# Causal masking of the query-row score maxima moved from TensorE to a fused VectorE masked reduction

A Trainium2 kernel in raw Bass, reviewed for correctness before it was run.

## The reference

~~~python
import numpy as np
import jax
import jax.numpy as jnp
def _softmax(x, axis=-1):
    return jax.nn.softmax(x, axis=axis)
def _gelu(x):
    return jax.nn.gelu(x, approximate=True)
def _silu(x):
    return jax.nn.silu(x)
def _sigmoid(x):
    return jax.nn.sigmoid(x)
def _layernorm(x, axis=-1, eps=1e-05):
    m = jnp.mean(x, axis=axis, keepdims=True)
    v = jnp.var(x, axis=axis, keepdims=True)
    return (x - m) / jnp.sqrt(v + eps)
def _scatter_add(tgt, idx, src, axis=0):
    return tgt.at[idx].add(src)
def _segment_sum(src, seg, n):
    return jax.ops.segment_sum(src, seg, n)
kernel_name = 'mk_seq_preln_d2_jaxref_r8_e3ba84'
def setup_inputs(seed: int=0):
    np.random.seed(seed)
    _w = jnp.asarray
    def _L0_attn_setup():
        import jax, jax.numpy as jnp
        import numpy as np
        FEATS = 128
        HEAD = 16
        HEAD_DIM = FEATS // HEAD
        EPS = 1e-12
        def _l2norm(t):
            n = jnp.sqrt(jnp.sum(t * t, axis=-1, keepdims=True))
            return t / jnp.maximum(n, EPS)
        key = jax.random.key(seed)
        ks = jax.random.split(key, 10)
        s = 0.02
        inp = {'x': jax.random.normal(ks[0], (4, 256, FEATS), dtype=jnp.float32), 'Wq': jax.random.normal(ks[1], (FEATS, FEATS), dtype=jnp.float32) * s, 'bq': jnp.zeros((FEATS,), dtype=jnp.float32), 'Wk': jax.random.normal(ks[2], (FEATS, FEATS), dtype=jnp.float32) * s, 'bk': jnp.zeros((FEATS,), dtype=jnp.float32), 'Wv': jax.random.normal(ks[3], (FEATS, FEATS), dtype=jnp.float32) * s, 'bv': jnp.zeros((FEATS,), dtype=jnp.float32), 'Wo': jax.random.normal(ks[4], (FEATS, FEATS), dtype=jnp.float32) * s, 'bo': jnp.zeros((FEATS,), dtype=jnp.float32), 'm': jnp.full((HEAD,), 0.5, dtype=jnp.float32)}
        return inp
    _L0_attn_in = _L0_attn_setup()
    def _L0_ffn_setup():
        import jax, jax.numpy as jnp
        import numpy as np
        DIM = 128
        INTER = 128
        N_EXPERTS = 8
        TOPK = 2
        N_SHARED = 2
        key = jax.random.key(seed)
        ks = jax.random.split(key, 10)
        s = 0.02
        return {'x': jax.random.normal(ks[0], (4, 256, DIM), dtype=jnp.float32), 'gate_w': jax.random.normal(ks[1], (N_EXPERTS, DIM), dtype=jnp.float32) * s, 'gate_bias': jax.random.normal(ks[2], (N_EXPERTS,), dtype=jnp.float32) * s, 'w1': jax.random.normal(ks[3], (N_EXPERTS, INTER, DIM), dtype=jnp.float32) * s, 'w3': jax.random.normal(ks[4], (N_EXPERTS, INTER, DIM), dtype=jnp.float32) * s, 'w2': jax.random.normal(ks[5], (N_EXPERTS, DIM, INTER), dtype=jnp.float32) * s, 'sw1': jax.random.normal(ks[6], (N_SHARED * INTER, DIM), dtype=jnp.float32) * s, 'sw3': jax.random.normal(ks[7], (N_SHARED * INTER, DIM), dtype=jnp.float32) * s, 'sw2': jax.random.normal(ks[8], (DIM, N_SHARED * INTER), dtype=jnp.float32) * s}
    _L0_ffn_in = _L0_ffn_setup()
    def _L1_attn_setup():
        import jax, jax.numpy as jnp
        import numpy as np
        EMBED_DIM = 128
        NUM_HEADS = 16
        HEAD_DIM = EMBED_DIM // NUM_HEADS
        WINDOW_SIZE = 32
        SCALE = 1.0 / np.sqrt(HEAD_DIM)
        def _band_mask(T):
            i = jnp.arange(T)[:, None]
            j = jnp.arange(T)[None, :]
            full = j > i
            band = full & (j >= i - (WINDOW_SIZE - 1))
            return band
        key = jax.random.key(seed)
        kx, kq, kk, kv, ko = jax.random.split(key, 5)
        B, T, C = (2, 256, EMBED_DIM)
        x = jax.random.normal(kx, (B, T, C), dtype=jnp.float32)
        s = 1.0 / np.sqrt(C)
        Wq = jax.random.uniform(kq, (C, C), dtype=jnp.float32, minval=-s, maxval=s)
        Wk = jax.random.uniform(kk, (C, C), dtype=jnp.float32, minval=-s, maxval=s)
        Wv = jax.random.uniform(kv, (C, C), dtype=jnp.float32, minval=-s, maxval=s)
        Wo = jax.random.uniform(ko, (C, C), dtype=jnp.float32, minval=-s, maxval=s)
        return {'x': x, 'Wq': Wq, 'Wk': Wk, 'Wv': Wv, 'Wo': Wo}
    _L1_attn_in = _L1_attn_setup()
    def _L1_ffn_setup():
        import jax, jax.numpy as jnp
        import numpy as np
        import math
        B, L, D = (4, 512, 128)
        F = 512
        E = 16
        CAP_FACTOR = 1.0
        EPS = 1e-05
        key = jax.random.key(seed)
        ks = jax.random.split(key, 8)
        std = 0.02
        return {'x': jax.random.normal(ks[0], (B, L, D), dtype=jnp.float32), 'norm_weight': jnp.ones((D,), dtype=jnp.float32), 'router_weight': jax.random.normal(ks[1], (E, D), dtype=jnp.float32) * std, 'router_bias': jnp.zeros((E,), dtype=jnp.float32), 'fc1_weight': jax.random.normal(ks[2], (E, F, D), dtype=jnp.float32) * std, 'fc1_bias': jnp.zeros((E, F), dtype=jnp.float32), 'fc2_weight': jax.random.normal(ks[3], (E, D, F), dtype=jnp.float32) * std, 'fc2_bias': jnp.zeros((E, D), dtype=jnp.float32)}
    _L1_ffn_in = _L1_ffn_setup()
    _d = {'L0_attn_x': _L0_attn_in['x'], 'L0_attn_Wq': _L0_attn_in['Wq'], 'L0_attn_bq': _L0_attn_in['bq'], 'L0_attn_Wk': _L0_attn_in['Wk'], 'L0_attn_bk': _L0_attn_in['bk'], 'L0_attn_Wv': _L0_attn_in['Wv'], 'L0_attn_bv': _L0_attn_in['bv'], 'L0_attn_Wo': _L0_attn_in['Wo'], 'L0_attn_bo': _L0_attn_in['bo'], 'L0_attn_m': _L0_attn_in['m'], 'L0_ffn_gate_w': _L0_ffn_in['gate_w'], 'L0_ffn_gate_bias': _L0_ffn_in['gate_bias'], 'L0_ffn_w1': _L0_ffn_in['w1'], 'L0_ffn_w3': _L0_ffn_in['w3'], 'L0_ffn_w2': _L0_ffn_in['w2'], 'L0_ffn_sw1': _L0_ffn_in['sw1'], 'L0_ffn_sw3': _L0_ffn_in['sw3'], 'L0_ffn_sw2': _L0_ffn_in['sw2'], 'L1_attn_Wq': _L1_attn_in['Wq'], 'L1_attn_Wk': _L1_attn_in['Wk'], 'L1_attn_Wv': _L1_attn_in['Wv'], 'L1_attn_Wo': _L1_attn_in['Wo'], 'L1_ffn_norm_weight': _L1_ffn_in['norm_weight'], 'L1_ffn_router_weight': _L1_ffn_in['router_weight'], 'L1_ffn_router_bias': _L1_ffn_in['router_bias'], 'L1_ffn_fc1_weight': _L1_ffn_in['fc1_weight'], 'L1_ffn_fc1_bias': _L1_ffn_in['fc1_bias'], 'L1_ffn_fc2_weight': _L1_ffn_in['fc2_weight'], 'L1_ffn_fc2_bias': _L1_ffn_in['fc2_bias']}
    _x0 = _d['L0_attn_x']
    _d['L0_attn_x'] = jax.random.normal(jax.random.fold_in(jax.random.key(seed), 1), (16, 512, 128), dtype=_x0.dtype)
    del _x0
    return _d
def reference(L0_attn_x, L0_attn_Wq, L0_attn_bq, L0_attn_Wk, L0_attn_bk, L0_attn_Wv, L0_attn_bv, L0_attn_Wo, L0_attn_bo, L0_attn_m, L0_ffn_gate_w, L0_ffn_gate_bias, L0_ffn_w1, L0_ffn_w3, L0_ffn_w2, L0_ffn_sw1, L0_ffn_sw3, L0_ffn_sw2, L1_attn_Wq, L1_attn_Wk, L1_attn_Wv, L1_attn_Wo, L1_ffn_norm_weight, L1_ffn_router_weight, L1_ffn_router_bias, L1_ffn_fc1_weight, L1_ffn_fc1_bias, L1_ffn_fc2_weight, L1_ffn_fc2_bias):
    def _L0_attn_ref(x, Wq, bq, Wk, bk, Wv, bv, Wo, bo, m):
        import jax, jax.numpy as jnp
        import numpy as np
        FEATS = 128
        HEAD = 16
        HEAD_DIM = FEATS // HEAD
        EPS = 1e-12
        def _l2norm(t):
            n = jnp.sqrt(jnp.sum(t * t, axis=-1, keepdims=True))
            return t / jnp.maximum(n, EPS)
        b, n, f = x.shape
        def proj(W, bias):
            y = x @ W + bias
            return y.reshape(b, n, HEAD, HEAD_DIM).transpose(0, 2, 1, 3)
        q = _l2norm(proj(Wq, bq))
        k = _l2norm(proj(Wk, bk))
        v = proj(Wv, bv)
        sim = jnp.einsum('bhid,bhjd->bhij', q, k)
        sigma_m = jax.nn.sigmoid(m).reshape(1, HEAD, 1, 1)
        scaling = jnp.asarray(n, dtype=x.dtype) ** sigma_m
        attn = sim / scaling
        out = jnp.einsum('bhij,bhjd->bhid', attn, v)
        out = out.transpose(0, 2, 1, 3).reshape(b, n, f)
        return out @ Wo + bo
    def _L0_ffn_ref(x, gate_w, gate_bias, w1, w3, w2, sw1, sw3, sw2):
        import jax, jax.numpy as jnp
        import numpy as np
        DIM = 128
        INTER = 128
        N_EXPERTS = 8
        TOPK = 2
        N_SHARED = 2
        shape = x.shape
        xt = x.reshape(-1, shape[-1])
        scores = jax.nn.softmax((xt @ gate_w.T).astype(jnp.float32), axis=-1)
        _, idx = jax.lax.top_k(scores + gate_bias, TOPK)
        weights = jnp.take_along_axis(scores, idx, axis=1).astype(x.dtype)
        y = jnp.zeros_like(xt)
        for e in range(N_EXPERTS):
            gate_e = jnp.sum(jnp.where(idx == e, weights, 0.0), axis=1)
            h = jax.nn.silu(xt @ w1[e].T) * (xt @ w3[e].T)
            y = y + gate_e[:, None] * (h @ w2[e].T)
        z = jax.nn.silu(xt @ sw1.T) * (xt @ sw3.T) @ sw2.T
        return (y + z).reshape(shape)
    def _L1_attn_ref(x, Wq, Wk, Wv, Wo):
        import jax, jax.numpy as jnp
        import numpy as np
        EMBED_DIM = 128
        NUM_HEADS = 16
        HEAD_DIM = EMBED_DIM // NUM_HEADS
        WINDOW_SIZE = 32
        SCALE = 1.0 / np.sqrt(HEAD_DIM)
        def _band_mask(T):
            i = jnp.arange(T)[:, None]
            j = jnp.arange(T)[None, :]
            full = j > i
            band = full & (j >= i - (WINDOW_SIZE - 1))
            return band
        B, T, C = x.shape
        H, D = (NUM_HEADS, HEAD_DIM)
        q = jnp.einsum('btc,oc->bto', x, Wq).reshape(B, T, H, D)
        k = jnp.einsum('btc,oc->bto', x, Wk).reshape(B, T, H, D)
        v = jnp.einsum('btc,oc->bto', x, Wv).reshape(B, T, H, D)
        att = jnp.einsum('bqhd,bkhd->bhqk', q, k) * SCALE
        mask = _band_mask(T)
        att = jnp.where(mask[None, None, :, :], -jnp.inf, att)
        att = jax.nn.softmax(att, axis=-1)
        out = jnp.einsum('bhqk,bkhd->bqhd', att, v).reshape(B, T, C)
        return jnp.einsum('btc,oc->bto', out, Wo)
    def _L1_ffn_ref(x, norm_weight, router_weight, router_bias, fc1_weight, fc1_bias, fc2_weight, fc2_bias):
        import jax, jax.numpy as jnp
        import numpy as np
        import math
        B, L, D = (4, 512, 128)
        F = 512
        E = 16
        CAP_FACTOR = 1.0
        EPS = 1e-05
        b, l, d = x.shape
        n_tokens = b * l
        n_experts = router_weight.shape[0]
        capacity = max(1, math.ceil(CAP_FACTOR * n_tokens / n_experts))
        top_k = min(capacity, n_tokens)
        xf = x.reshape(n_tokens, d)
        rms = jnp.sqrt(jnp.mean(xf * xf, axis=-1, keepdims=True) + EPS)
        xn = xf / rms * norm_weight
        logits = xn @ router_weight.T + router_bias
        probs = jax.nn.softmax(logits, axis=-1)
        _, idx = jax.lax.top_k(logits.T, top_k)
        xe = xn[idx]
        h = jnp.einsum('ecd,efd->ecf', xe, fc1_weight) + fc1_bias[:, None, :]
        h = jax.nn.gelu(h, approximate=False)
        y = jnp.einsum('ecf,edf->ecd', h, fc2_weight) + fc2_bias[:, None, :]
        gates = jnp.take_along_axis(probs.T, idx, axis=1)
        flat_idx = idx.reshape(-1)
        contrib = (y * gates[:, :, None]).reshape(-1, d)
        output = jnp.zeros((n_tokens, d), dtype=x.dtype).at[flat_idx].add(contrib)
        gate_sums = jnp.zeros((n_tokens, 1), dtype=x.dtype).at[flat_idx].add(gates.reshape(-1, 1))
        assigned = gate_sums > 0
        output = jnp.where(assigned, output / jnp.where(assigned, gate_sums, 1.0), output)
        return output.reshape(b, l, d)
    x = L0_attn_x
    x = x + _L0_attn_ref(_layernorm(x, axis=-1), L0_attn_Wq, L0_attn_bq, L0_attn_Wk, L0_attn_bk, L0_attn_Wv, L0_attn_bv, L0_attn_Wo, L0_attn_bo, L0_attn_m)
    x = x + _L0_ffn_ref(_layernorm(x, axis=-1), L0_ffn_gate_w, L0_ffn_gate_bias, L0_ffn_w1, L0_ffn_w3, L0_ffn_w2, L0_ffn_sw1, L0_ffn_sw3, L0_ffn_sw2)
    x = x + _L1_attn_ref(_layernorm(x, axis=-1), L1_attn_Wq, L1_attn_Wk, L1_attn_Wv, L1_attn_Wo)
    x = x + _L1_ffn_ref(_layernorm(x, axis=-1), L1_ffn_norm_weight, L1_ffn_router_weight, L1_ffn_router_bias, L1_ffn_fc1_weight, L1_ffn_fc1_bias, L1_ffn_fc2_weight, L1_ffn_fc2_bias)
    return x
_drawn_inputs = setup_inputs
def setup_inputs(seed=0):
    import zlib
    import numpy as np
    out = dict(_drawn_inputs(seed))
    spreads = {'L0_attn_bq': (0.0, 0.414),
     'L0_attn_bk': (0.0, 0.1),
     'L0_attn_bv': (0.0, 0.1),
     'L0_attn_bo': (0.0, 0.1),
     'L0_attn_m': (0.5, 0.6),
     'L1_ffn_norm_weight': (1.0, 0.6),
     'L1_ffn_router_bias': (0.0, 2.0),
     'L1_ffn_fc1_bias': (0.0, 0.465),
     'L1_ffn_fc2_bias': (0.0, 0.304)}
    factors = {'L0_ffn_gate_w': 8.0,
     'L0_ffn_gate_bias': 8.0,
     'L0_ffn_w1': 8.0,
     'L0_ffn_w3': 8.0,
     'L0_ffn_w2': 8.0,
     'L0_ffn_sw1': 4.682,
     'L0_ffn_sw3': 4.79,
     'L0_ffn_sw2': 4.686,
     'L1_attn_Wq': 3.133,
     'L1_attn_Wk': 3.044,
     'L1_ffn_fc1_weight': 3.35}
    for name, (base, spread) in spreads.items():
        noise = np.random.default_rng([zlib.crc32(name.encode()), seed]).standard_normal(out[name].shape)
        drawn = base * np.exp(spread * noise) if base else spread * noise
        out[name] = jnp.asarray(drawn.astype(out[name].dtype))
    for name, factor in factors.items():
        out[name] = (out[name] * factor).astype(out[name].dtype)
    return out
~~~

## The kernel before

This version passed the check below.

Parts that the change does not touch are left out, as marked.

~~~python
import numpy as np
import concourse.bass as bass
import concourse.mybir as mybir
from contextlib import ExitStack
F32, BF16, F16, I32, I16 = mybir.dt.float32, mybir.dt.bfloat16, mybir.dt.float16, mybir.dt.int32, mybir.dt.int16
ALU = mybir.AluOpType
ACT = mybir.ActivationFunctionType
X = mybir.AxisListType.X
P = 128
BATCH, SEQ, D = 16, 512, 128
Q = SEQ // P
TOK = BATCH * SEQ
TILES = TOK // P
HEADS, HD = 16, 8
E0, TOPK, SHARED = 8, 2, 2
U0 = E0 + SHARED
E1, FF = 16, 512
CAP = TOK // E1
FC = FF // P
CC = CAP // P
EPS = 1e-5
L2_EPS_SQ = 1e-24
SCALE = float(1.0 / np.sqrt(HD))
MASKED = -1.0e38
PARTS = 3
QK_ROWS = PARTS * PARTS * HD
MX_ROW = QK_ROWS
K_ROWS = QK_ROWS + PARTS
FILLS = HEADS // 2 * 5
ROW = D + E1
CROW = D + 4
GJ = TILES // 8
def build_kernel(nc, a, out):
    ctx = ExitStack()
    with ctx:
        def sb(name, shape, dt=F32):
            return ctx.enter_context(nc.sbuf_tensor(name, shape, dt))
        early = ExitStack()
        def sb1(name, shape, dt=F32):
            return early.enter_context(nc.sbuf_tensor(name, shape, dt))
        def sem(name):
            return ctx.enter_context(nc.semaphore(name))
        qk_parts = nc.dram_tensor("qk_parts", (BATCH, 2, PARTS, P, SEQ), BF16, kind="Internal").ap()
        xn_rows = nc.dram_tensor("xn_rows", (TOK, ROW), F32, kind="Internal").ap()
        sum_rows = nc.dram_tensor("sum_rows", (TOK, CROW), F32, kind="Internal").ap()
        lists = nc.dram_tensor("lists", (E1, CAP), I32, kind="Internal").ap()
        fa = [ctx.enter_context(nc.psum_tensor(f"fa{i}", [P, 512], F32)) for i in range(3)]
        facc = ctx.enter_context(nc.psum_tensor("facc", [P, 512], F32))
        ba = [ctx.enter_context(nc.psum_tensor(f"ba{i}", [P, 512], F32)) for i in range(3)]
        bo = ctx.enter_context(nc.psum_tensor("bo", [P, 512], F32))
        ident = sb("ident", [P, P])
        zrow = sb("zrow", [P, CROW])
        identb = sb("identb", [P, P], BF16)
        mask_q = sb("mask_q", [P, P], BF16)
        mask_k = sb("mask_k", [P, P], BF16)
        pick = sb("pick", [P, E0, P], BF16)
        blockdiag = sb("blockdiag", [P, HEADS, HD])
        below = sb("below", [P, E0, E0])
        same_e = sb("same_e", [P, P])
        earlier_e = sb("earlier_e", [P, P])
        mhalf = sb("mhalf", [P, P])
        pcol = sb("pcol", [P, 1])
        tcol = sb("tcol", [P, 8, GJ])
        own4 = sb("own4", [P, 4])
        x3 = sb("x3", [P, TILES, D])
        logits_flat = sb("logits", [P, TILES, E1])
        w_kvq = sb1("w_kvq", [P, 3 * D])
        b_kvq = sb1("b_kvq", [P, 3 * D])
        w_o0 = sb1("w_o0", [P, D])
        b_o0 = sb1("b_o0", [P, D])
        m_b = sb1("m_b", [P, HEADS])
        inv_scaling = sb1("inv_scaling", [P, HEADS])
        kv_scale = sb1("kv_scale", [P, HEADS, HD])
        gate_w = sb1("gate_w", [P, E0])
        gate_b = sb1("gate_b", [P, E0])
        w1 = sb1("w1", [P, U0, P])
        w3 = sb1("w3", [P, U0, P])
        w2 = sb1("w2", [P, U0, P])
        w_q1 = sb1("w_q1", [P, D])
        w_k1 = sb1("w_k1", [P, D])
        w_v1 = sb1("w_v1", [P, D])
        w_o1 = sb1("w_o1", [P, D])
        norm_w = sb1("norm_w", [P, D])
        router_w = sb1("router_w", [P, E1])
        router_b = sb1("router_b", [P, E1])
        xin = sb1("xin", [P, Q, D])
        xres = sb1("xres", [P, Q, D])
# ... lines 88 to 94 left out
        f_n = sb1("f_n", [P, Q, D])
        f_nT = sb1("f_nT", [P, SEQ])
        kvq = sb1("kvq", [P, Q, 3 * D])
        sq = sb1("sq", [P, Q, 2 * D])
        qnT = sb1("qnT", [P, SEQ])
        kvm = sb1("kvm", [P, P])
        kvo = sb1("kvo", [P, P])
# ... lines 102 to 112 left out
        gparts = sb1("gparts", [P, Q, PARTS, E0], BF16)
        gT = sb1("gT", [P, SEQ], BF16)
        sil = sb1("sil", [P, 2, SEQ])
        th = sb1("th", [P, 2, SEQ])
        gb = sb1("gb", [P, 2, SEQ])
        hh = sb1("hh", [P, 2, SEQ])
        yT = sb1("yT", [P, SEQ])
        b_st = sb1("b_st", [P, Q, 6])
        b_mv = sb1("b_mv", [P, Q, 2])
        b_ve = sb1("b_ve", [P, Q])
        b_rs = sb1("b_rs", [P, Q])
        b_n = sb1("b_n", [P, Q, D])
        b_nT = sb1("b_nT", [P, SEQ])
        qkp = sb1("qkp", [P, 2, PARTS, SEQ], BF16)
        qkr = sb1("qkr", [P, 2, SEQ])
        vp = sb1("vp", [P, Q, HEADS, 32])
        QT = sb1("QT", [P, HEADS, SEQ], BF16)
        KT = sb1("KT", [P, HEADS, SEQ], BF16)
        nm = sb1("nm", [P, Q, HEADS])
        nmr = sb1("nmr", [P, Q, HEADS])
        nmp = sb1("nmp", [P, 2, Q, PARTS, HEADS // 2], BF16)
        nmT = sb1("nmT", [PARTS * HEADS // 2, 2, SEQ], BF16)
        probs = sb1("probs", [P, 3, 5, SEQ])
        oT = sb1("oT", [P, SEQ])
        rden = sb1("rden", [P, Q, 4])
        ao = sb1("ao", [P, Q, D])
# ... lines 139 to 143 left out
        W = TOK // 8
# ... lines 145 to 149 left out
        def sb2(name, shape, dt=F32):
            return choice.enter_context(nc.sbuf_tensor(name, shape, dt))
# ... lines 152 to 154 left out
        def sb3(name, shape, dt=F32):
            return search.enter_context(nc.sbuf_tensor(name, shape, dt))
# ... lines 157 to 172 left out
        LT = sb3("LT", [P, W])
# ... lines 174 to 209 left out
        S = {n: sem(n) for n in names}
        block = ctx.enter_context(nc.Block())
        FW, EW, BW = 16 * 11, 16 * 3, 16 * 7
        def apart(eng):
            eng.nop(nofuse=True)
        def bcast_rows(v, n):
            return v.rearrange("(o n) -> o n", o=1)[0].partition_broadcast(P)
        first, beside = 3, [4] * (U0 - 2) + [3, 2]
        assert first + sum(beside) == FILLS
# ... lines 219 to 237 left out
        def _(sp):
# ... lines 239 to 264 left out
            def back_dmas(b, half):
# ... lines 266 to 271 left out
                for i in range(PARTS):
                    for j in range(PARTS):
                        r = (i * PARTS + j) * HD
                        for t, w, part in ((QT, 0, i), (KT, 1, j)):
                            sp.dma_start(t[r:r + HD, heads], qk_parts[b, w, part].rearrange("(h d) t -> d h t", d=HD)[:, heads])\
                              .then_inc(S[f"s_qk{half}"], 16)
            def max_dmas(b, half):
# ... lines 279 to 281 left out
                for c in range(PARTS):
                    sp.dma_start(QT[MX_ROW + c:MX_ROW + c + 1, half * n:(half + 1) * n], nmT[c * n:(c + 1) * n, half, :])\
                      .then_inc(S[f"s_mx{half}"], 16)
            def row_dmas(b):
                sp.wait_ge(S["s_prob"], b + 1)
                apart(sp)
                sp.dma_start(xn_rows[bass.ts(b, SEQ)].rearrange("(q p) c -> p q c", p=P), row[:]).then_inc(S["s_rowd"], 16)
            def load_x(b):
                sp.wait_ge(S["s_lnf"], b)
# ... lines 291 to 325 left out
                sp.dma_start(fc1[k][:], a["L1_ffn_fc1_weight"][:, e]).then_inc(S[f"s_fw{k}"], 16)
                sp.dma_start(fc2[k][:], a["L1_ffn_fc2_weight"][:, e]).then_inc(S[f"s_fw{k}"], 16)
                sp.dma_start(fb2[k][:], a["L1_ffn_fc2_bias"][e].partition_broadcast(P)).then_inc(S[f"s_fw{k}"], 16)
            weights(0, 0)
            weights(1, 1)
            with sp.Fori(1, E1 // 2) as i:
                for k in range(2):
                    sp.wait_ge(S["s_ys"], 2 * i + k - 1)
                    apart(sp)
                    weights(2 * i + k, k)
            sp.wait_ge(S["s_sc"], 16 * CC * E1)
            n = TILES // 4
            rows = sum_rows.rearrange("(t p) c -> p t c", p=P)
            for k in range(4):
                sp.dma_start(sums[:, k * n:(k + 1) * n], rows[:, k * n:(k + 1) * n]).then_inc(S[f"s_sum{k}"], 16)
            for k in range(4):
                sp.wait_ge(S["s_fin"], k + 1)
                sp.wait_ge(S["s_finp"], k + 1)
                sp.dma_start(out.rearrange("b (q p) d -> p (b q) d", p=P)[:, k * n:(k + 1) * n], x3[:, k * n:(k + 1) * n]).then_inc(S["s_out"], 16)
            sp.wait_ge(S["s_out"], 64)
        @block.gpsimd
        def _(pool):
            c = [1]
            def const(ins):
                c[0] += 1
                ins.then_inc(S["s_cst"], 1)
                pool.wait_ge(S["s_cst"], c[0])
            pool.memset(zrow[:], 0.0).then_inc(S["s_cst"], 1)
            pool.wait_ge(S["s_cst"], 1)
            for t in (ident, identb):
                const(pool.memset(t[:], 0.0))
                const(pool.affine_select(t[:], t[:], [[-1, P]], ALU.not_equal, 1.0, base=0, channel_multiplier=1))
            const(pool.memset(mask_q[:], 0.0))
            const(pool.affine_select(mask_q[:], mask_q[:], [[-1, P]], ALU.is_ge, MASKED, base=0, channel_multiplier=1))
            const(pool.memset(mask_k[:], 0.0))
            const(pool.affine_select(mask_k[:], mask_k[:], [[1, P]], ALU.is_ge, MASKED, base=0, channel_multiplier=-1))
            const(pool.memset(pick[:], 0.0))
            for part in range(PARTS):
                const(pool.affine_select(pick[:], pick[:], [[-1, E0], [0, P]], ALU.not_equal, 1.0, base=-E0 * part, channel_multiplier=1))
            const(pool.memset(blockdiag[:], 1.0))
            const(pool.affine_select(blockdiag[:], blockdiag[:], [[-HD, HEADS], [0, HD]], ALU.is_ge, 0.0, base=0, channel_multiplier=1))
            const(pool.affine_select(blockdiag[:], blockdiag[:], [[HD, HEADS], [0, HD]], ALU.is_ge, 0.0, base=HD - 1, channel_multiplier=-1))
            const(pool.memset(below[:], 1.0))
            const(pool.affine_select(below[:], below[:], [[1, E0], [-1, E0]], ALU.is_ge, 0.0, base=-1, channel_multiplier=0))
            const(pool.iota(pcol[:], [[1, 1]], base=0, channel_multiplier=1, allow_small_or_imprecise_dtypes=True))
            const(pool.iota(tcol[:], [[1, 8], [8, GJ]], base=0, channel_multiplier=0, allow_small_or_imprecise_dtypes=True))
            const(pool.memset(mhalf[:], -0.5))
            pool.memset(gT[:], 0.0).then_inc(S["s_one"], 1)
            def power(dst, src, ready, done, count):
                pool.wait_ge(S[ready], count)
                pool.tensor_tensor(dst, src, mhalf[:, 0:src.shape[-1]], ALU.pow).then_inc(S[done], 1)
            def gated(f, e):
                pool.wait_ge(S["s_t"], E0 * f + e + 1)
                pool.wait_ge(S["s_gbc"], E0 * f + e + 1)
                pool.wait_ge(S["s_ym"], U0 * f + max(e - 1, 0))
                pool.tensor_tensor(hh[:, e % 2], th[:, e % 2], gb[:, e % 2], ALU.mult).then_inc(S["s_h"], 1)
            def x_phase(f, b, t, g):
                for e in range(U0):
                    if t is not None and e == 5:
                        power(b_rs[:], b_ve[:], "s_vart", "s_rst", 2 * t + 1)
                    if g is not None and e == 3:
                        power(f_rs[:, 0:Q], f_ve[:, 0:Q], "s_varf", "s_rsf", 2 * g + 1)
                    if g is not None and e == 5:
                        pool.wait_ge(S["s_x"], 16 * g + 16)
                        pool.wait_ge(S["s_wfront"], FW)
                        pool.wait_ge(S["s_x1"], g)
                        pool.tensor_tensor(xres[:], xin[:], b_o0[:, None, :].to_broadcast([P, Q, D]), ALU.add).then_inc(S["s_xres"], 1)
# ... lines 393 to 409 left out
            for m in range(1 - GJ, GJ):
                if m == 1 - GJ:
                    const(pool.memset(same_e[:], 0.0))
                    const(pool.memset(earlier_e[:], 0.0))
                const(pool.affine_select(same_e[:], same_e[:], [[-1, P]], ALU.not_equal, 1.0, base=E1 * m, channel_multiplier=1))
                if m > 0:
                    const(pool.affine_select(earlier_e[:], earlier_e[:], [[-1, P]], ALU.not_equal, 1.0, base=E1 * m, channel_multiplier=1))
            pool.wait_ge(S["s_prob"], BATCH)
            pool.wait_ge(S["s_rowd"], 16 * BATCH)
# ... lines 419 to 421 left out
            pool.memset(target[:], CAP - 0.5).then_inc(S["s_ec"], 1)
            pool.iota(steps3[:], [[1, 3]], base=1, channel_multiplier=0, allow_small_or_imprecise_dtypes=True).then_inc(S["s_ec"], 1)
            pool.tensor_copy(tile_of[:], tcol[:, :, :, None].to_broadcast([P, 8, GJ, E1])).then_inc(S["s_ec"], 1)
            pool.iota(lows[:], [[-TILES, 16]], base=0, channel_multiplier=0, allow_small_or_imprecise_dtypes=True).then_inc(S["s_ec"], 1)
            pool.iota(known[:], [[0, 4], [P * TILES + P, 16]], base=-15 * (P * TILES + P), channel_multiplier=0,
                      allow_small_or_imprecise_dtypes=True).then_inc(S["s_ec"], 1)
            pool.wait_ge(S["s_cnt3"], 16)
# ... lines 429 to 449 left out
                pool.wait_ge(S["s_sc"], 16 * CC * e)
                apart(pool)
                for c in range(CC):
                    pool.indirect_dma_start(sum_rows, bass.IndirectOffsetOnAxis(cur[k][:, c:c + 1], 0), contrib[k % 2][:, c], None,
                                            compute_op=ALU.add).then_inc(S["s_sc"], 16)
            with pool.Fori(0, E1 // 4 - 1) as i:
                for k in range(4):
                    pool_expert(4 * i + k, k)
            for k in range(4):
                pool_expert(E1 - 4 + k, k, k < 2)
            n = TILES // 4
            for k in range(4):
                t = slice(k * n + n // 2, (k + 1) * n)
                pool.wait_ge(S["s_scaled"], k + 1)
                pool.tensor_tensor(x3[:, t], x3[:, t], sums[:, t, 0:D], ALU.add).then_inc(S["s_finp"], 1)
        def scores(pe, b, n, by_key):
            pair, f = divmod(n, 5)
            h = 2 * pair + (f // 2 if f < 4 else 0)
            bank = ba[n % 3]
            if f in (0, 2):
                groups = [(h, 3 if not by_key else 0, 0)]
            elif f in (1, 3):
                groups = [(h, 2, 0), (h, 0, 384)] if not by_key else [(h, 1, 0), (h, 3, 384)]
            else:
                groups = [(h, 1, 0), (h + 1, 1, 256)] if not by_key else [(h, 2, 0), (h + 1, 2, 256)]
            for head, blk, col in groups:
                if by_key:
                    w = SEQ - blk * P
                    pe.matmul(bank[:, col:col + w], lhsT=KT[0:K_ROWS, head, blk * P:(blk + 1) * P],
                              rhs=QT[0:K_ROWS, head, blk * P:], start=True, stop=False)
                    last = pe.matmul(bank[:, col:col + P], lhsT=identb[:], rhs=mask_k[:], start=False, stop=True)
                else:
                    w = (blk + 1) * P
                    pe.matmul(bank[:, col:col + w], lhsT=QT[0:QK_ROWS, head, blk * P:(blk + 1) * P],
                              rhs=KT[0:QK_ROWS, head, 0:w], start=True, stop=False)
                    last = pe.matmul(bank[:, col + w - P:col + w], lhsT=identb[:], rhs=mask_q[:], start=False, stop=True)
            last.then_inc(S["s_st" if by_key else "s_S"], 1)
        def prob_block(h, blk):
            slot, k = (h // 2) % 3, h % 2
            if blk == 0:
                return probs[:, slot, 2 * k, :]
            if blk == 1:
                return probs[:, slot, 2 * k + 1, 0:384]
            if blk == 3:
                return probs[:, slot, 2 * k + 1, 384:512]
            return probs[:, slot, 4, 256 * k:256 * k + 256]
        @block.tensor
        def _(pe):
            def transposes(bank, src, done):
                for q in range(Q):
                    last = pe.transpose(bank[:, q * P:(q + 1) * P], src[:, q], ident[:])
                last.then_inc(S[done], 1)
            def f_turn_x(f):
                pe.wait_ge(S["s_lnf"], f + 1)
                pe.wait_ge(S["s_sil"], U0 * f)
                transposes(fa[0], f_n, "s_T1")
            def f_kvq(f, half):
                pe.wait_ge(S["s_nT1"], f + 1)
                for q in range(2 * half, 2 * half + 2):
                    if q == 0:
                        pe.wait_ge(S["s_hs"], SHARED * f)
                    if q == 3:
                        pe.wait_ge(S["s_kvqe"], Q * f + 1)
                    pe.matmul(fa[(q + 1) % 3][:, 0:3 * D], lhsT=f_nT[:, q * P:(q + 1) * P], rhs=w_kvq[:],
                              start=True, stop=True).then_inc(S["s_kvq"], 1)
            def f_kv(f):
                pe.wait_ge(S["s_kqn"], f + 1)
                pe.wait_ge(S["s_kvqe"], Q * f + Q)
                for q in range(Q):
# ... lines 519 to 540 left out
            def f_turn_gates(f):
                pe.wait_ge(S["s_gp"], f + 1)
                apart(pe)
                for q in range(Q):
                    last = pe.transpose(fa[2][:].bitcast(BF16)[0:PARTS * E0, q * P:(q + 1) * P],
                                        gparts[:, q].rearrange("p c e -> p (c e)"), identb[:])
                last.then_inc(S["s_gTp"], 1)
            def up(b, e):
# ... lines 549 to 608 left out
            T_STEPS = {1: t_turn, 2: t_out, 8: t_turn_row, 9: t_router}
            def turn_maxima(b, half):
# ... lines 611 to 616 left out
                for q in range(Q):
                    last = pe.transpose(bo[:].bitcast(BF16)[0:PARTS * HEADS // 2, q * P:(q + 1) * P],
                                        nmp[:, half, q].rearrange("p c h -> p (c h)"), identb[:])
                last.then_inc(S["s_nmt"], 1)
            def x_phase(f, b, t, g):
                def fill(n):
                    if b is None:
                        return
                    if n == 0:
                        pe.wait_ge(S["s_qk0"], 16 * 2 * PARTS * PARTS * (b + 1))
# ... lines 627 to 629 left out
                    if n >= 3:
                        pe.wait_ge(S["s_red"], FILLS * b + n - 2)
                    scores(pe, b, n, False)
                if isinstance(f, int) and f == 0:
                    pe.wait_ge(S["s_wexperts"], EW)
# ... lines 635 to 676 left out
            def y_phase(b, f, r, t):
# ... lines 678 to 689 left out
                def outputs(k):
# ... lines 691 to 693 left out
                    else:
                        pe.wait_ge(S["s_norm"], 4 * b + k)
                    for blk in range(Q):
                        for j in range(4):
                            last = pe.matmul(bo[32 * j:32 * j + 32, blk * P:], lhsT=vp[:, blk, 4 * k + j],
                                             rhs=prob_block(4 * k + j, blk), start=blk == 0, stop=blk == Q - 1)
                    last.then_inc(S["s_pv"], 1)
                def turn_outputs(k):
# ... lines 702 to 754 left out
            last.then_inc(S["s_LTt"], 1)
            def across(col, pattern, src, ready, n, done):
                pe.wait_ge(S[ready], n)
                pe.matmul(fa[2][:, col:col + src.shape[-1]], lhsT=pattern[:], rhs=src[:], start=True, stop=True).then_inc(S[done], 1)
            with pe.Fori(0, 8) as i:
                pe.wait_ge(S["s_cnt3"], i + 1)
# ... lines 761 to 806 left out
            pe_expert(E1 - 2, 0)
            pe_expert(E1 - 1, 1, False)
        @block.scalar
        def _(act):
# ... lines 811 to 815 left out
            act.wait_ge(S["s_scal"], 3)
            act.activation(inv_scaling[:], inv_scaling[:], ACT.Exp, scale=-float(np.log(SEQ))).then_inc(S["s_scal"], 1)
            def x_phase(f, b, t, g):
                for e in range(U0):
# ... lines 820 to 826 left out
                    if f is not None and e == 0:
                        copy(gT[0:PARTS * E0, :], fa[2][:].bitcast(BF16)[0:PARTS * E0, 0:SEQ], "s_gTp", f + 1, "s_gT")
                    if f is not None and e < E0:
                        act.wait_ge(S["s_h"], E0 * f + max(e - 1, 0))
                        copy(gb[:, e % 2], fa[2][:], "s_gb", E0 * f + e + 1, "s_gbc")
                    if t is not None:
# ... lines 833 to 840 left out
                if b is not None:
                    copy(nmT[:, 0], bo[:].bitcast(BF16)[0:PARTS * HEADS // 2, 0:SEQ], "s_nmt", 2 * b + 1, "s_nmT")
                if f is not None:
                    copy(yT[:], facc[:], "s_ym", U0 * f + U0, "s_yT")
                if g is not None:
                    copy(f_nT[:], fa[0][:], "s_T1", g + 1, "s_nT1")
            def y_phase(b, f, r, t):
                def exps(pair):
                    if b is None:
                        return
                    for f_ in range(5):
                        n = 5 * pair + f_
                        act.wait_ge(S["s_st"], FILLS * b + n + 1)
                        if f_ == 0:
                            act.wait_ge(S["s_pv"], 4 * b + max(pair - 1, 0) // 2)
                        act.activation(probs[:, pair % 3, f_], ba[n % 3][:], ACT.Exp, scale=SCALE).then_inc(S["s_exp"], 1)
                if t is not None:
                    act.wait_ge(S["s_l1x"], t + 1)
                    act.activation(l1[:], l1[:], ACT.Exp).then_inc(S["s_ex1"], 1)
                if b is not None:
                    copy(nmT[:, 1], bo[:].bitcast(BF16)[0:PARTS * HEADS // 2, 0:SEQ], "s_nmt", 2 * b + 2, "s_nmT")
                exps(0)
                if r is not None:
# ... lines 864 to 922 left out
            act_expert(E1 - 2, 0)
            act_expert(E1 - 1, 1, False)
            n = TILES // 4
            for k in range(4):
# ... lines 927 to 931 left out
        def _(dve):
            class Steps:
                def __init__(self, name, per_batch):
                    self.sem, self.per, self.n, self.b, self.paired = S[name], per_batch, 0, 0, False
                def start(self, b):
                    assert self.n in (0, self.per), self.n
# ... lines 938 to 955 left out
                def join(self):
                    self.paired = False
                    dve.wait_ge(self.sem, self.b * self.per + self.n)
                    apart(dve)
# ... lines 960 to 969 left out
            dve.memset(vp[:], 0.0).then_inc(S["s_pad"], 1)
            dve.memset(KT[64:96], 1.0).then_inc(S["s_pad"], 1)
            dve.wait_ge(S["s_pad"], 2)
            dve.memset(vp[:, :, :, HD:HD + 1], 1.0).then_inc(S["s_pad"], 1)
# ... lines 974 to 994 left out
            def f_l2(f):
                dve.wait_ge(S["s_sq"], f + 1)
                fc.halves(lambda q: dve.tensor_reduce(n2[:, q], sq[:, q].rearrange("p q (g d) -> p (q g) d", d=HD), X, ALU.add))
                fc.halves(lambda q: dve.tensor_scalar(n2[:, q], n2[:, q], L2_EPS_SQ, None, ALU.max))
                fc.halves(lambda q: dve.tensor_scalar(rn[:, q].bitcast(I32), n2[:, q].bitcast(I32), -0.5, float(0x5F3759DF), ALU.mult, ALU.add))
                f_newton(1)
# ... lines 1001 to 1025 left out
            def f_logits(f):
                dve.wait_ge(S["s_lgm"], f + 1)
                dve.tensor_copy(lg[:], fa[1][:, 0:Q * E0].rearrange("p (q e) -> p q e", q=Q)).then_inc(S["s_lge"], 1)
                dve.wait_ge(S["s_lge"], f + 1)
                fc(dve.tensor_reduce(lm[:], lg[:], X, ALU.max))
                dve.tensor_tensor(lg[:], lg[:], lm[:, :, None].to_broadcast([P, Q, E0]), ALU.subtract).then_inc(S["s_lgx"], 1)
            def f_gates(f):
                dve.wait_ge(S["s_exf"], f + 1)
                bc = lambda t, q: t[:, q, :, None].to_broadcast([P, Q // 2, E0, E0])
                fc.halves(lambda q: dve.tensor_reduce(ls[:, q], sc[:, q], X, ALU.add))
                fc.halves(lambda q: dve.reciprocal(ls[:, q], ls[:, q]))
                fc.halves(lambda q: dve.tensor_tensor(sc[:, q], sc[:, q], ls[:, q, None].to_broadcast([P, Q // 2, E0]), ALU.mult))
                fc.halves(lambda q: dve.tensor_tensor(bs[:, q], sc[:, q], gate_b[:, None, :].to_broadcast([P, Q // 2, E0]), ALU.add))
                others = lambda q: bs[:, q, None, :].to_broadcast([P, Q // 2, E0, E0])
                fc.halves(lambda q: dve.tensor_tensor(eq[:, q], others(q), bc(bs, q), ALU.is_equal))
                fc.halves(lambda q: dve.tensor_tensor(gt[:, q], others(q), bc(bs, q), ALU.is_gt))
            def f_rank(f):
                fc.halves(lambda q: dve.tensor_tensor(eq[:, q], eq[:, q], below[:, None].to_broadcast([P, Q // 2, E0, E0]), ALU.mult))
                fc.halves(lambda q: dve.tensor_tensor(gt[:, q], gt[:, q], eq[:, q], ALU.add))
                fc.halves(lambda q: dve.tensor_reduce(rank[:, q], gt[:, q], X, ALU.add))
                fc.halves(lambda q: dve.scalar_tensor_tensor(gates[:, q], rank[:, q], TOPK - 0.5, sc[:, q], ALU.is_lt, ALU.mult))
                fc.halves(lambda q: dve.tensor_copy(gparts[:, q, 0], gates[:, q]))
                fc.halves(lambda q: dve.tensor_tensor(gres[:, q], gates[:, q], gparts[:, q, 0], ALU.subtract))
                fc.halves(lambda q: dve.tensor_copy(gparts[:, q, 1], gres[:, q]))
                fc.join()
                dve.tensor_tensor(gparts[:, :, 2], gres[:], gparts[:, :, 1], ALU.subtract).then_inc(S["s_gp"], 1)
            def product(f, e):
                dve.wait_ge(S["s_sil"], U0 * f + e + 1)
                dve.wait_ge(S["s_h3"], U0 * f + e + 1)
                if e < E0:
                    dve.wait_ge(S["s_h"], E0 * f + max(e - 1, 0))
                    dve.tensor_tensor(th[:, e % 2], sil[:, e % 2], fa[1][:], ALU.mult).then_inc(S["s_t"], 1)
                else:
                    dve.wait_ge(S["s_ym"], U0 * f + e - 1)
                    dve.tensor_tensor(hh[:, e % 2], sil[:, e % 2], fa[1][:], ALU.mult).then_inc(S["s_hs"], 1)
            def maxima(b, n):
                pair, f = divmod(n, 5)
                h, bank = 2 * pair + (f // 2 if f < 4 else 0), ba[n % 3]
                dve.wait_ge(S["s_S"], FILLS * b + n + 1)
                if f in (0, 2):
                    last = dve.tensor_reduce(nm[:, 3, h:h + 1], bank[:], X, ALU.max, negate=True)
                elif f in (1, 3):
                    dve.tensor_reduce(nm[:, 2, h:h + 1], bank[:, 0:384], X, ALU.max, negate=True)
                    last = dve.tensor_reduce(nm[:, 0, h:h + 1], bank[:, 384:512], X, ALU.max, negate=True)
                else:
                    last = dve.tensor_reduce(nm[:, 1, h:h + 2], bank[:].rearrange("p (h k) -> p h k", h=2), X, ALU.max, negate=True)
                last.then_inc(S["s_red"], 1)
            def x3_of(b):
                return x3[:, b * Q:(b + 1) * Q] if isinstance(b, int) else x3[:, bass.ts(b, Q)]
            def t_x3(t):
                tc.start(t)
                dve.wait_ge(S["s_wo"], t + 1)
                x3t = x3_of(t)
                dve.tensor_tensor(x3t, bo[:].rearrange("p (q d) -> p q d", q=Q), x3t, ALU.add).then_inc(S["s_x3"], 1)
            def t_stats(t):
                dve.wait_ge(S["s_x3"], t + 1)
                apart(dve)
                stats(tc, x3_of(t), b_st, b_mv)
                dve.tensor_scalar(b_ve[:], b_mv[:, :, 1], EPS, None, ALU.add).then_inc(S["s_vart"], 1)
            def t_center(t):
                dve.wait_ge(S["s_rst"], 2 * t + 1)
                dve.wait_ge(S["s_rowd"], 16 * t)
                center(lambda q: row[:, q, 0:D], x3_of(t), b_mv, b_rs, "s_y")
            def t_square(t):
                dve.wait_ge(S["s_ysq"], Q * t + Q)
                dve.tensor_scalar(b_ve[:], ysq[:], 1.0 / D, EPS, ALU.mult, ALU.add).then_inc(S["s_vart"], 1)
            def t_rms(t):
                dve.wait_ge(S["s_rst"], 2 * t + 2)
                dve.wait_ge(S["s_y"], t + 1)
                for q in range(Q):
                    last = dve.scalar_tensor_tensor(row[:, q, 0:D], row[:, q, 0:D], b_rs[:, q:q + 1], norm_w[:], ALU.mult, ALU.mult)
                last.then_inc(S["s_row"], 1)
            def t_logits(t):
                dve.wait_ge(S["s_l1"], t + 1)
                lb = logits_flat[:, t * Q:(t + 1) * Q] if isinstance(t, int) else logits_flat[:, bass.ts(t, Q)]
                dve.tensor_tensor(lb, bo[:, 0:Q * E1].rearrange("p (q e) -> p q e", q=Q),
                                  router_b[:, None, :].to_broadcast([P, Q, E1]), ALU.add).then_inc(S["s_l1c"], 1)
                dve.wait_ge(S["s_l1c"], t + 1)
                apart(dve)
                tc(dve.tensor_reduce(l1m[:], lb, X, ALU.max))
                dve.tensor_tensor(l1[:], lb, l1m[:, :, None].to_broadcast([P, Q, E1]), ALU.subtract).then_inc(S["s_l1x"], 1)
            def t_probs(t):
# ... lines 1108 to 1111 left out
            T_STEPS = {3: t_x3, 4: t_stats, 5: t_center, 6: t_square, 7: t_rms}
            def x_phase(f, b, t, g):
                def max_parts(half, step):
                    heads = slice(half * HEADS // 2, (half + 1) * HEADS // 2)
                    if step == 0:
                        dve.wait_ge(S["s_red"], FILLS * b + (half + 1) * FILLS // 2)
                        mc(dve.tensor_copy(nmp[:, half, :, 0], nm[:, :, heads]), False)
                    elif step == 1:
                        mc.last()
                        mc(dve.tensor_tensor(nmr[:, :, heads], nm[:, :, heads], nmp[:, half, :, 0], ALU.subtract), False)
                    elif step == 2:
                        mc.last()
                        mc(dve.tensor_copy(nmp[:, half, :, 1], nmr[:, :, heads]), False)
                    else:
                        mc.last()
# ... lines 1127 to 1167 left out
            def y_phase(b, f, r, t):
                def outputs(k):
                    if b is None:
                        return
                    dve.wait_ge(S["s_pv"], 4 * b + k + 1)
                    dve.tensor_copy(oT[:], bo[:]).then_inc(S["s_oT"], 1)
                def norm(k):
                    if b is None:
                        return
                    dve.wait_ge(S["s_tr"], 4 * b + k + 1)
                    o4 = bo[:].rearrange("p (q j r) -> p q j r", q=Q, j=4)
# ... lines 1179 to 1219 left out
            dve.wait_ge(S["s_LTt"], 1)
            ks(dve.tensor_scalar(LT[:, 0:512], fa[0][:], 0.0, None, ALU.add), False)
            ks(dve.tensor_scalar(LT[:, 512:], fa[1][:], 0.0, None, ALU.add))
            dve.wait_ge(S["s_ec"], 6)
# ... lines 1224 to 1231 left out
            def digits(first, data, key):
                with dve.Fori(first, first + 8) as i:
# ... lines 1234 to 1236 left out
                    for k in range(2):
                        last = dve.tensor_scalar(passed[:, k], data[:], cand[:, k:k + 1], None, ALU.is_ge, ALU.add, accum_out=cnts[:, k:k + 1])
                    last.then_inc(S["s_cnt"], 1)
                    dve.wait_ge(S["s_tot"], i + 1)
                    sr(dve.scalar_tensor_tensor(okm[:], fa[2][:, 0:3], 0.0, targets[:], ALU.add, ALU.is_ge, accum_out=digit[:]))
                    sr(dve.scalar_tensor_tensor(key[:], digit[:], step[:], key[:], ALU.mult, ALU.add))
                    dve.tensor_scalar(step[:], step[:], 0.25, None, ALU.mult).then_inc(S["s_step"], 1)
# ... lines 1244 to 1301 left out
            for half in range(2):
# ... lines 1303 to 1306 left out
                for l in range(16):
                    last = dve.tensor_scalar(stairs[:, n, 0, l], rows, float(-P * l), 0.0, ALU.add, ALU.max)
                last.then_inc(S["s_hot"], 1)
            dve.wait_ge(S["s_list"], 1)
            for q, bank in enumerate([ba[0], ba[1], ba[2], bo]):
                dve.tensor_tensor(diag[:, q], bank[:, 0:P].rearrange("p (w l e) -> p w l e", w=2, e=4),
                                  own4[:, None, None, :].to_broadcast([P, 2, 16, 4]), ALU.mult).then_inc(S["s_diag"], 1)
            dve.wait_ge(S["s_diag"], 4)
# ... lines 1315 to 1364 left out
def layout(i):
# ... lines 1366 to 1382 left out
    o["L1_ffn_fc2_weight"] = i["L1_ffn_fc2_weight"].reshape(E1, D, FC, P).transpose(3, 0, 2, 1)
    return {n: np.ascontiguousarray(v) for n, v in o.items()}
def kernel(**inputs):
    import concourse.bacc as bacc
    from concourse.bass_utils import run_bass_kernel_spmd
    nc = bacc.Bacc("TRN2", target_bir_lowering=False, num_devices=1)
    arrays = layout(inputs)
    a = {n: nc.dram_tensor("in_" + n, v.shape, mybir.dt.from_np(v.dtype), kind="ExternalInput").ap() for n, v in arrays.items()}
    out = nc.dram_tensor("out", (BATCH, SEQ, D), F32, kind="ExternalOutput").ap()
# ... lines 1392 to 1395 left out
~~~

## The change

The first pass over the layer-1 attention scores needs only each query row's negated causal maximum. The change drops the extra identity-times-mask matmul that TensorE ran for every query block. VectorE adds the mask and takes the minimum of the negated sum in one `tensor_tensor_reduce` straight from PSUM. `mask_q` becomes a 512-wide strip with the triangle in its last 128 columns, so one slice `mask_q[:, SEQ - w:]` serves every block width.

~~~diff
--- before.py
+++ after.py
@@ -50,9 +50,10 @@
         bo = ctx.enter_context(nc.psum_tensor("bo", [P, 512], F32))
         ident = sb("ident", [P, P])
         zrow = sb("zrow", [P, CROW])
         identb = sb("identb", [P, P], BF16)
-        mask_q = sb("mask_q", [P, P], BF16)
+        mask_q = sb("mask_q", [P, SEQ], BF16)
+        masked = sb("masked", [P, SEQ], BF16)
         mask_k = sb("mask_k", [P, P], BF16)
         pick = sb("pick", [P, E0, P], BF16)
         blockdiag = sb("blockdiag", [P, HEADS, HD])
         below = sb("below", [P, E0, E0])
@@ -355,9 +356,10 @@
             for t in (ident, identb):
                 const(pool.memset(t[:], 0.0))
                 const(pool.affine_select(t[:], t[:], [[-1, P]], ALU.not_equal, 1.0, base=0, channel_multiplier=1))
             const(pool.memset(mask_q[:], 0.0))
-            const(pool.affine_select(mask_q[:], mask_q[:], [[-1, P]], ALU.is_ge, MASKED, base=0, channel_multiplier=1))
+            last_ = mask_q[:, SEQ - P:]
+            const(pool.affine_select(last_, last_, [[-1, P]], ALU.is_ge, MASKED, base=0, channel_multiplier=1))
             const(pool.memset(mask_k[:], 0.0))
             const(pool.affine_select(mask_k[:], mask_k[:], [[1, P]], ALU.is_ge, MASKED, base=0, channel_multiplier=-1))
             const(pool.memset(pick[:], 0.0))
             for part in range(PARTS):
@@ -479,11 +481,10 @@
                               rhs=QT[0:K_ROWS, head, blk * P:], start=True, stop=False)
                     last = pe.matmul(bank[:, col:col + P], lhsT=identb[:], rhs=mask_k[:], start=False, stop=True)
                 else:
                     w = (blk + 1) * P
-                    pe.matmul(bank[:, col:col + w], lhsT=QT[0:QK_ROWS, head, blk * P:(blk + 1) * P],
-                              rhs=KT[0:QK_ROWS, head, 0:w], start=True, stop=False)
-                    last = pe.matmul(bank[:, col + w - P:col + w], lhsT=identb[:], rhs=mask_q[:], start=False, stop=True)
+                    last = pe.matmul(bank[:, col:col + w], lhsT=QT[0:QK_ROWS, head, blk * P:(blk + 1) * P],
+                                     rhs=KT[0:QK_ROWS, head, 0:w], start=True, stop=True)
             last.then_inc(S["s_st" if by_key else "s_S"], 1)
         def prob_block(h, blk):
             slot, k = (h // 2) % 3, h % 2
             if blk == 0:
@@ -1061,15 +1062,20 @@
             def maxima(b, n):
                 pair, f = divmod(n, 5)
                 h, bank = 2 * pair + (f // 2 if f < 4 else 0), ba[n % 3]
                 dve.wait_ge(S["s_S"], FILLS * b + n + 1)
+                def lowest(head, blk, col):
+                    w = (blk + 1) * P
+                    return dve.tensor_tensor_reduce(masked[:, 0:w], bank[:, col:col + w], mask_q[:, SEQ - w:], -1.0, -MASKED, ALU.add, ALU.min,
+                                                    nm[:, blk, head:head + 1])
                 if f in (0, 2):
-                    last = dve.tensor_reduce(nm[:, 3, h:h + 1], bank[:], X, ALU.max, negate=True)
+                    last = lowest(h, 3, 0)
                 elif f in (1, 3):
-                    dve.tensor_reduce(nm[:, 2, h:h + 1], bank[:, 0:384], X, ALU.max, negate=True)
-                    last = dve.tensor_reduce(nm[:, 0, h:h + 1], bank[:, 384:512], X, ALU.max, negate=True)
+                    lowest(h, 2, 0)
+                    last = lowest(h, 0, 384)
                 else:
-                    last = dve.tensor_reduce(nm[:, 1, h:h + 2], bank[:].rearrange("p (h k) -> p h k", h=2), X, ALU.max, negate=True)
+                    lowest(h, 1, 0)
+                    last = lowest(h + 1, 1, 256)
                 last.then_inc(S["s_red"], 1)
             def x3_of(b):
                 return x3[:, b * Q:(b + 1) * Q] if isinstance(b, int) else x3[:, bass.ts(b, Q)]
             def t_x3(t):
~~~

## The check

The check is the build for the chip, then a run in the instruction-level simulator with its race detector on. The run must end, and the outputs must be finite and agree with the reference within bounds. The ways it can end:

A. it passes
B. a data race: two accesses to the same memory (SBUF, PSUM or DRAM) that nothing orders, a PSUM bank conflict among them
C. a semaphore race: a wait that different increments can meet, or an increment or clear that is not ordered with a wait and can change what the wait sees
D. deadlock or hang: instructions wait on each other for ever, whether the build finds the cycle, the simulator stops, or the run times out
E. NaN or inf turns up in an output or on the way
F. wrong values: finite, but they differ from the reference by more than the check allows
G. a read of memory that was never written or still holds another tile's data, or an access out of bounds
H. the build refuses the kernel: no space, an operand or instruction that the hardware rules do not allow, or a check of the builder such as low-precision accumulation
I. the chip stops the program with an error

## The review, before the run

**Scratch `masked` (least trusted).** Every `lowest` call writes `masked[:, 0:w]`, whatever the fill, head or column.
- For `f in (1, 3)`, `lowest(h, 2, 0)` writes columns 0:384. `lowest(h, 0, 384)` then writes columns 0:128, with no increment or wait between the two.
- For `f == 4`, both calls write columns 0:256, again back to back.
- Across fills, the only wait in `maxima` is `dve.wait_ge(S["s_S"], FILLS * b + n + 1)`. TensorE fill n waits for `s_red` at `FILLS * b + n - 2`, so that chain proves only fill n-3 complete. Fills n-1 and n-2 may still be writing the same bytes.
- Three slots indexed by `n % 3`, written at `col:col + w`, would be ordered by this chain. One slot is not.

The values in `masked` are never read, so the result cannot suffer. The question is whether the race detector accepts two VectorE writes to the same bytes without a semaphore.

The Trainium skill's VectorE page says the drain between operations is a start-to-start gap and not a visibility fence. Its measurements are of read-after-write, so they do not settle write-after-write.

The older code separates such writes. `dve.wait_ge(S["s_pad"], 2)` stands between the two memsets of `vp`. The counting loop gives each candidate its own `passed[:, k]`. The old `maxima` wrote only distinct `nm` cells. No line closes this suspicion.

**`mask_q`.** GpSimd writes it once and VectorE now reads it. The number of `const` calls is unchanged (one memset, one select), so every `s_cst` threshold keeps its meaning. TensorE read `mask_q` before and so must have waited for it. `s_S` carries that order to VectorE, provided TensorE's wait was left in place. Safe.

**Score banks.** `lowest` reads `ba[n % 3]` after `s_S`. TensorE refills after `s_red` at n-2. `last.then_inc(S["s_red"], 1)` sits on the second operation, and in-order completion covers the first, as before. There are still `FILLS` = 40 increments per batch on each semaphore. Safe.

**Matmul flags.** The query branch is now `start=True, stop=True`. Two groups share a bank at columns 0 and 384, or 0 and 256. The second start clears written-bits but not data, and nothing accumulates afterwards. Safe.

**Shapes and mask geometry.** w = (blk+1)·128. `mask_q[:, SEQ - w:]` has w columns with the triangle in its last 128, exactly the diagonal block. Column ranges 0:384 with 384:512, and 0:256 with 256:512, fit the bank. The select keeps `p - col >= 0`, so each row retains its diagonal.

**Numerics.** The operation computes -(s + mask) and takes a minimum starting from 1e38, which is the old negated maximum. 1e38 is finite in BF16 and FP32. `nm` is FP32. If the reduction used BF16-rounded values, the softmax shift would move slightly and cancel between numerator and denominator. The scale/scalar argument meaning is taken on trust.

**Operand rules.** One input is in PSUM and one in SBUF, both starting at partition 0. The output is in SBUF, so no narrow PSUM write occurs. A BF16 output beside an FP32 minimum should not count as low-precision accumulation.

**Space.** `mask_q` grows by 768 bytes and `masked` adds 1024, so 1792 bytes per partition. The visible persistent and early tensors total about 202,400 bytes against about 212,990 usable (208 KiB). That leaves about 10.6 KB for 23 omitted lines. The `row` tile (2.3 KB), two 1 KB gate comparison tiles and small statistics come to about 7 to 9 KB. It probably fits, narrowly.

**Deadlock.** No wait was added and no increment removed.

Chances: A 34%, B 46%, C 1%, D 1%, E 1%, F 4%, G 1%, H 11%, I 1%.

Forecast: B

## The result

The version failed with a data race.

~~~text
RaceCondition: Single-core race (core 0)
WRITE(masked) without proper synchronization with prior op WRITE(masked) which is DVE instruction #209, but this WRITE is only synchronized with DVE instructions through #207.
Prior Instruction I-5634 : DVE TENSOR_TENSOR_REDUCE_ADD_MIN wait:S[s_S]>=1 out=[dt.bfloat16@masked_set:[[512, 128], [1, 512]], dt.float32@nm_set+48:[[64, 128], [1, 1]]] in=[dt.float32@ba0_set:[[512, 128], [1, 512]], dt.bfloat16@mask_q_set:[[512, 128], [1, 512]], 100000000000000000000000000000000000000, -1] isa_opcode=174 verify=True op_name=TENSOR_TENSOR_REDUCE_ADD_MIN rd1_en=True subdim=0 shape=CustomDveShape.TTSS imm2=0.0 row=1 perf_max=0 stateful=False 
Current Instruction I-5636 : DVE TENSOR_TENSOR_REDUCE_ADD_MIN wait:S[s_S]>=2 out=[dt.bfloat16@masked_set:[[512, 128], [1, 384]], dt.float32@nm_set+32:[[64, 128], [1, 1]]] in=[dt.float32@ba1_set:[[512, 128], [1, 384]], dt.bfloat16@mask_q_set+128:[[512, 128], [1, 384]], 100000000000000000000000000000000000000, -1] isa_opcode=174 verify=True op_name=TENSOR_TENSOR_REDUCE_ADD_MIN rd1_en=True subdim=0 shape=CustomDveShape.TTSS imm2=0.0 row=1 perf_max=0 stateful=False 
~~~

## The repair

A later version passed the same check. Against the failing version:

~~~diff
--- before.py
+++ after.py
@@ -46,19 +46,18 @@
         lists = nc.dram_tensor("lists", (E1, CAP), I32, kind="Internal").ap()
         fa = [ctx.enter_context(nc.psum_tensor(f"fa{i}", [P, 512], F32)) for i in range(3)]
         facc = ctx.enter_context(nc.psum_tensor("facc", [P, 512], F32))
         ba = [ctx.enter_context(nc.psum_tensor(f"ba{i}", [P, 512], F32)) for i in range(3)]
         bo = ctx.enter_context(nc.psum_tensor("bo", [P, 512], F32))
         ident = sb("ident", [P, P])
         zrow = sb("zrow", [P, CROW])
         identb = sb("identb", [P, P], BF16)
         mask_q = sb("mask_q", [P, SEQ], BF16)
-        masked = sb("masked", [P, SEQ], BF16)
         mask_k = sb("mask_k", [P, P], BF16)
         pick = sb("pick", [P, E0, P], BF16)
         blockdiag = sb("blockdiag", [P, HEADS, HD])
         below = sb("below", [P, E0, E0])
         same_e = sb("same_e", [P, P])
         earlier_e = sb("earlier_e", [P, P])
         mhalf = sb("mhalf", [P, P])
         pcol = sb("pcol", [P, 1])
         tcol = sb("tcol", [P, 8, GJ])
@@ -1057,21 +1056,22 @@
                     dve.wait_ge(S["s_h"], E0 * f + max(e - 1, 0))
                     dve.tensor_tensor(th[:, e % 2], sil[:, e % 2], fa[1][:], ALU.mult).then_inc(S["s_t"], 1)
                 else:
                     dve.wait_ge(S["s_ym"], U0 * f + e - 1)
                     dve.tensor_tensor(hh[:, e % 2], sil[:, e % 2], fa[1][:], ALU.mult).then_inc(S["s_hs"], 1)
             def maxima(b, n):
                 pair, f = divmod(n, 5)
                 h, bank = 2 * pair + (f // 2 if f < 4 else 0), ba[n % 3]
                 dve.wait_ge(S["s_S"], FILLS * b + n + 1)
+                apart(dve)
                 def lowest(head, blk, col):
                     w = (blk + 1) * P
-                    return dve.tensor_tensor_reduce(masked[:, 0:w], bank[:, col:col + w], mask_q[:, SEQ - w:], -1.0, -MASKED, ALU.add, ALU.min,
+                    return dve.tensor_tensor_reduce(bank[:, col:col + w], bank[:, col:col + w], mask_q[:, SEQ - w:], -1.0, -MASKED, ALU.add, ALU.min,
                                                     nm[:, blk, head:head + 1])
                 if f in (0, 2):
                     last = lowest(h, 3, 0)
                 elif f in (1, 3):
                     lowest(h, 2, 0)
                     last = lowest(h, 0, 384)
                 else:
                     lowest(h, 1, 0)
                     last = lowest(h + 1, 1, 256)
~~~

## Which parts matter

Each of these was run through the same check:

- only the part of the repair at lines 1066 to 1068 (from `def lowest(head, blk, col):`) of the failing version: passed the check

## Why

The fault is the shared scratch output. Every call of `lowest` names `masked[:, 0:w]` as the destination of its elementwise result, whichever fill, head, bank or column it works on. There is one `masked` tensor, so all the calls write overlapping bytes.

The two instructions in the message can be counted out.
- The prior one waits for `S[s_S]>=1`, reads 512 columns of `ba0` and writes `nm` at offset 48. That is batch 0, n = 0, f = 0: `lowest(h, 3, 0)` with h = 0, since 3·16 + 0 = 48.
- The current one waits for `S[s_S]>=2`, reads 384 columns of `ba1`, takes `mask_q` from offset 128 = 512 − 384 and writes `nm` at offset 32 = 2·16 + 0. That is n = 1, f = 1: `lowest(h, 2, 0)`.

The first writes columns 0:512 of `masked` and the second writes columns 0:384.

Nothing orders the two. The only wait in `maxima` is `dve.wait_ge(S["s_S"], FILLS * b + n + 1)`, which says that TensorE has filled the bank. It says something about an earlier VectorE operation only if TensorE waited, directly or through another engine, for that operation first. TensorE's wait on `s_red` stands under `if n >= 3:`, so fill 1 does not execute it. From fill 3 on it asks for `FILLS * b + n - 2`, which proves fills up to n − 3 complete and leaves n − 1 and n − 2 open. Hence VectorE instruction #209 is the prior write, while the current one is known to follow VectorE only through #207.

The old `maxima` had no such trouble: its `tensor_reduce` calls wrote only separate cells of `nm`. The fused instruction brought a second output, and the existing semaphores do not order that output between neighbouring fills.

The line that cures it is the new destination, `bank[:, col:col + w]` in place of `masked[:, 0:w]`. Each call now writes over the columns it has just read. Within one fill the two ranges are disjoint: 0:384 and 384:512, or 0:256 and 256:512. Neighbouring fills of a batch use different banks through `n % 3`. Within this pass over a batch the bank comes back at fill n + 3, whose TensorE write waits for `s_red` to cover fill n, and VectorE then waits for `s_S`. The conflicting bytes are gone, so this is a cure and not a silenced check. The banks are FP32, so the write meets the 4-byte rule for VectorE writes to PSUM.

The run of that part alone passed the check. Removing the declaration of `masked` is therefore tidying, and the added `apart(dve)` is not needed for this check.

The evidence does not settle whether the pair of writes inside one fill would have been reported by itself, because the message reports one conflict, at an earlier instruction. A rotation of three scratch tensors written at `col:col + w` would follow the same ordering; not run. What the instructions between #207 and #209 are is not shown. The order of each batch's first three fills against the previous users of the banks, and of its last three against the next users, lies in lines left out, and rests on the passing run.

## On a chip

By the code, the race should do no harm to the result: `masked` was introduced by this change and no line reads it, while the value that is used goes to a separate cell of `nm` for each call. The Trainium skill's VectorE page measures stale data for an unsynchronised read-after-write on one engine but gives no measurement of two overlapping writes, so that part is not shown.

## The review in hindsight

The review was right, and the deciding step was to treat the unused elementwise output as a real write and put numbers on the chain that might order it: "that chain proves only fill n-3 complete. Fills n-1 and n-2 may still be writing the same bytes." The reported pair is fills 0 and 1, one of the cases it named.

It also read the older code correctly as evidence of the rule. `dve.wait_ge(S["s_pad"], 2)` between two VectorE memsets of `vp` shows that program order on one engine was not taken as enough.

Its remark that slots indexed by `n % 3` and written at `col:col + w` would be ordered matches what the repair does with the banks themselves.

One small omission: for n below 3 the visible `s_red` wait is not executed at all, so fill 1 was the earliest certain cross-fill conflict. Stating that would have named the first failing pair, and it was readable from `if n >= 3:`. The 34% left on a pass came from doubt about whether the detector objects to two writes of dead data. The run answers that it does.

## What to carry to other kernels

When a reduction is replaced by a fused instruction that also writes an elementwise result, list that result as a new buffer and ask what orders its writes, even if nobody reads it. For two VectorE writes to the same bytes, look for a semaphore chain or an explicit drain between them; program order did not satisfy the race detector here. Compare the reuse distance of the scratch with the depth the existing waits prove: one slot under a three-deep chain raced here. Writing over the bank range that the existing semaphores already protect passed the check.
